# A change to a kernel

A Trainium2 kernel in raw Bass. Each change is traced through the code before it is run; then its result is given, and at the end why.

## The inputs

The reference program's inputs, by name, type and shape:

~~~text
x: float32 [50000, 96]
src: int32 [50000]
dst: int32 [50000]
edge_attr_32: float32 [50000, 32]
L0_gnn_W: float32 [96, 96]
L0_gnn_b: float32 [96]
L1_gnn_W1_msg: float32 [96, 96]
L1_gnn_W1_edge: float32 [32, 96]
L1_gnn_W1_root: float32 [96, 96]
L1_gnn_b1: float32 [96]
L1_gnn_W2_msg: float32 [96, 96]
L1_gnn_W2_edge: float32 [32, 96]
L1_gnn_W2_root: float32 [96, 96]
L1_gnn_b2: float32 [96]
L2_gnn_W: float32 [96, 96]
L2_gnn_b: float32 [96]
L3_gnn_W: float32 [96, 96]
L3_gnn_att_src: float32 [96]
L3_gnn_att_dst: float32 [96]
L3_gnn_bias: float32 [96]
~~~

## The kernel

This version passes the check below. Parts that the changes do not touch are left out, as marked.

~~~python
import numpy as np
import concourse.bass as bass
from concourse import mybir
from contextlib import ExitStack
F32 = mybir.dt.float32
I32 = mybir.dt.int32
F16 = mybir.dt.float16
ALU = mybir.AluOpType
ACT = mybir.ActivationFunctionType
D = 96
DE = 32
Q = 8
N_NODES = 50000
N_EDGES = 50000
RAW = 8
LATE = 43
K = 391
KP = K + K % 2
NP = 128 * K
EP = NP
NCH = (K + Q - 1) // Q
FIX = K
TR = EP + 128
YW = D + 2
COUNT, ROW = D, D + 1
BITS = 9
BIG = 1.0e38
FAR = 1 << 20
WHOLE = 1.5 * (1 << 23)
LN_EPS = 1e-5
MSG_EPS = 1e-7
LEAK = 0.01
LEAK_ATT = 0.2
LATE_COL = (NCH - 1) * Q
# ... lines 35 to 37 left out
class Stage(ExitStack):
    def __init__(self, nc):
        super().__init__()
        self.nc, self.sems = nc, []
    def sem(self, name):
        self.sems.append(self.enter_context(self.nc.semaphore(name)))
        return self.sems[-1]
def tiles(c):
    return min(Q, K - c * Q) if c < NCH else 1
def cols(c):
    first = c * Q if c < NCH else FIX
    return slice(first, first + tiles(c))
def rows(table, c):
    if c < NCH:
        return table[0:EP, :].rearrange("(p k) d -> p k d", p=128)[:, cols(c), :]
    return table[EP:TR, :].rearrange("(p k) d -> p k d", k=1)
STARTS = [b * Q for b in range(NCH - 1)] + [NCH * Q - 8, NCH * Q - 4, K, K + 1]
NL = len(STARTS) - 2
def width(c):
    return STARTS[c + 1] - STARTS[c]
def span(c):
    return slice(STARTS[c], STARTS[c + 1])
def part_of(table, c):
    if c < NL:
        return table[0:EP, :].rearrange("(p k) d -> p k d", p=128)[:, span(c), :]
    return table[EP:TR, :].rearrange("(p k) d -> p k d", k=1)
def sums_of(hist, c):
    return hist.rearrange("(p k) d -> p k d", p=128)[:, span(c), :]
def place(G, c):
    slot, first = STARTS[c] // Q % G.shape[1], STARTS[c] % Q
    return G[:, slot, first:first + width(c), :]
def fours(c):
    return sum((width(i) + 3) // 4 for i in range(c))
class Landed:
    def __init__(self, k, name, slots, first=0):
        self.first = first
        self.slots = [k.sem(f"{name}_gathered{s}") for s in range(slots)]
        self.late = [k.sem(f"{name}_late{c}") for c in range(NCH, NL)]
    def of(self, c):
        return self.slots[c % len(self.slots)] if c < NCH else self.late[c - NCH]
    def by(self, c):
        return 16 * ((c - self.first) // len(self.slots) * Q + width(c)) if c < NCH else 16 * width(c)
def entering(step):
    return range(NCH - 1, NL) if step == NCH - 1 else range(step, min(step + 1, NCH - 1))
def due(step, late):
    return [step] if 0 <= step < NL else [NL] if step == NL + late else []
def links(c, q):
    return STARTS[c] + q - c
def kept_before(s, slots):
    return sum(c % slots == s for c in range(NCH - 1))
def select_head(dve, k, F, tile, w):
    dve.tensor_scalar(F[:, 0, 0:w], F[:, 0, 0:w], k.head_early[:, 0:1], None, ALU.mult)
    dve.drain()
    for c in range(NCH - 1, NL):
        for q in range(width(c)):
            at = STARTS[c] + q
            dve.scalar_tensor_tensor(F[:, 0, 0:w], tile(c)[:, q, 0:w], k.dead[:, at:at + 1], F[:, 0, 0:w],
                                     ALU.mult, ALU.add)
            dve.drain()
def make_pick(dve, k):
    for q in range(K - LATE_COL):
        dve.tensor_scalar(k.pick[:, q, :], k.ident[:, :], k.dead[:, LATE_COL + q:LATE_COL + q + 1], None, ALU.mult)
def pick_head(pe, k, out, tile, w, begun):
    for c in range(NCH - 1, NL):
        for q in range(width(c)):
            at = STARTS[c] + q
            last = pe.matmul(out, k.pick[:, at - LATE_COL, :], tile(c)[:, q, 0:w],
                             start=not begun and at == LATE_COL, stop=at == K - 1)
    return last
def rounds(n, s, of):
    return (n - s + of - 1) // of
def clear(sp, sems):
    numbers = sorted(s.num for s in sems)
    firsts = [n for n in numbers if n - 1 not in numbers]
    lasts = [n for n in numbers if n + 1 not in numbers]
    for first, last in zip(firsts, lasts):
        sp.sem_clear(range(first, last + 1))
def turn(pe, psum, tile_of, n, ident):
    for q in range(n):
        last = pe.transpose(psum[0:D, q * 128:(q + 1) * 128], tile_of(q), ident[:, :])
    return last
def split(dve, v, hi, lo, t, ti):
    dve.tensor_scalar(t, v, 0.5, 1.0 / K, ALU.add, ALU.mult)
    dve.drain()
    dve.tensor_copy(ti, t)
    dve.drain()
    dve.tensor_copy(hi, ti)
    dve.drain()
    dve.tensor_tensor(lo, hi, t, ALU.is_gt)
    dve.drain()
    dve.tensor_tensor(hi, hi, lo, ALU.subtract)
    dve.drain()
    return dve.scalar_tensor_tensor(lo, hi, float(-K), v, ALU.mult, ALU.add)
def norm_stats(dve, tile_of, n, st, mv, u, done):
    for q in range(n):
        dve.bn_stats(st[:, q, :], tile_of(q))
    dve.drain()
    for q in range(n):
        last = dve.bn_aggr(mv[:, u, q, :], st[:, q, :])
    last.then_inc(done, 1)
def norm_shift(dve, mv, rstd, shift, u, n, done):
    dve.scalar_tensor_tensor(shift[:, u, 0:n], mv[:, u, 0:n, 0], -1.0, rstd[:, u, 0:n],
                             ALU.mult, ALU.mult).then_inc(done, 1)
def norm_apply(act, tile_of, out_of, rstd, shift, u, n):
    for q in range(n):
        last = act.activation(out_of(q), tile_of(q), ACT.Identity, bias=shift[:, u, q:q + 1],
                              scale=rstd[:, u, q:q + 1])
    return last
def segment_kernel(nc, x, src_k, dst_ext, dst_before, starts, edge_k, W0, b0, W1m, W1e, W1r, b1, W2m, W2e, W2r, b2,
                   Wg, bg, Wa, att, ba, out):
    ctx = ExitStack()
    with ctx:
        def sb(name, shape, dt=F32):
            return ctx.enter_context(nc.sbuf_tensor(name, shape, dt))
        def sem(name):
            return ctx.enter_context(nc.semaphore(name))
        dram = lambda name, shape: nc.dram_tensor(name, shape, F32).ap()
# ... lines 155 to 167 left out
        k.before = shared[:, 0:128]
# ... lines 169 to 173 left out
        k.pid_k = sb("pid_k", [128, 1])
        k.eps = sb("eps", [128, 1])
        k.msg_eps = sb("msg_eps", [128, 1])
        k.src = sb("src", [128, K], I32)
# ... lines 178 to 185 left out
        k.through = sb("through", [D, 128])
# ... lines 187 to 194 left out
        k.O = sb("O", [128, K + 1, D])
# ... lines 196 to 206 left out
def numbering(nc, k, stage, src_k, dst_ext, x, xraw):
    exact = lambda c: 4 if c % 5 == 1 else 3
    ctx = ExitStack()
    with ctx:
        def sb(name, shape, dt=F32):
            return ctx.enter_context(nc.sbuf_tensor("nu_" + name, shape, dt))
        def ps(name):
            return ctx.enter_context(nc.psum_tensor("nu_" + name, [128, 512], F32))
        def sem(name):
            return stage.sem("nu_" + name)
# ... lines 217 to 239 left out
        E = sb("E", [128, K])
        raw = sb("raw", [128, RAW, Q, D])
        psC, psU, psO = ps("psC"), ps("psU"), ps("psO")
        table = nc.dram_tensor("nu_table", (NP + K, 1), F32).ap()
# ... lines 244 to 312 left out
        def _(dve):
            dve.memset(k.eps[:, :], LN_EPS)
            dve.memset(k.msg_eps[:, :], MSG_EPS)
            dve.wait_ge(k.dst_in, 32)
# ... lines 317 to 340 left out
            def amounts():
                dve.memset(g[:, :], 0.0)
                dve.tensor_tensor(fp[:, :], k.pid_k[:, :], offs[:, :], ALU.subtract)
                dve.tensor_tensor(t[:, :], k.next_same[:, :], lasts[:, :], ALU.mult)
                dve.drain()
                dve.tensor_copy(first_free[:, :], fp[:, :]).then_inc(start_known, 1)
                dve.tensor_copy(amount[:, 0, :], t[:, :])
                dve.drain()
            def compress(b):
                step, a, z = 1 << b, amount[:, b % 2, :], amount[:, (b + 1) % 2, :]
                dve.tensor_scalar(moved[:, b, :], a, 31 - b, 31, ALU.logical_shift_left, ALU.arith_shift_right)
                dve.drain()
                dve.scalar_tensor_tensor(z, moved[:, b, :], -1, a, ALU.bitwise_xor, ALU.bitwise_and)
                dve.drain()
                dve.copy_predicated(z[:, 0:K - step], moved[:, b, step:K], a[:, step:K])
                dve.drain()
# ... lines 357 to 392 left out
        def _(act):
            act.wait_ge(consts, 7)
            act.wait_ge(keyed, 1)
            for c in range(NCH):
                if c >= 2:
                    act.wait_ge(tallied, c - 1)
                for q in range(exact(c), tiles(c)):
                    made = act.activation(hot_lo[:, c % 2, q, :], k.iota_lo[:, :], ACT.Sign,
                                          bias=from_lo[:, c * Q + q:c * Q + q + 1])
                made.then_inc(upto_ready, 1)
        @block.tensor
# ... lines 404 to 419 left out
def entry(nc, k, stage, x, dst_before, starts, xs):
    RING = 8
    HOT = 4
    NHOT = (K + HOT - 1) // HOT
    YRING = 4
    HELD_BACK = 36
    TILES = RAW * Q
    GROUPS = TILES // HOT
    LOOKS = 3
    ctx = ExitStack()
    with ctx:
        def sb(name, shape, dt=F32):
            return ctx.enter_context(nc.sbuf_tensor("en_" + name, shape, dt))
        def ps(name, banks=1):
            return ctx.enter_context(nc.psum_tensor("en_" + name, [128, banks * 512], F32))
        def sem(name):
            return stage.sem("en_" + name)
# ... lines 437 to 449 left out
        after = sb("after", [128, 128])
# ... lines 451 to 463 left out
        width = 2 * HOT * KP
# ... lines 465 to 492 left out
        floored = sem("floored")
        rooted = sem("rooted")
        placed_rows = sem("placed_rows")
        x_in = [sem(f"x_in{u}") for u in range(YRING)]
# ... lines 497 to 507 left out
            def load(c):
                u = c % YRING
                if c >= YRING:
                    sp.wait_ge(x_out[u], 16 * (c // YRING))
                sp.dma_start(y[:, u, 0:tiles(c), 0:D], rows(x, c)).then_inc(x_in[u], 16)
# ... lines 513 to 540 left out
        def _(dve):
# ... lines 542 to 608 left out
            def write_table(i, values):
                dve.tensor_copy(ti[:, 0:K], values)
                dve.drain()
                dve.tensor_scalar(low_bits[:, :], ti[:, 0:K], 255, None, ALU.bitwise_and)
                dve.drain()
                dve.tensor_copy(table[:, i, 1, 0:K], low_bits[:, :])
                dve.tensor_tensor(table[:, i, 0, 0:K], values, low_bits[:, :], ALU.subtract).then_inc(tabled, 1)
            def look(n):
                i, tile = n // TILES, n % TILES
                dve.wait_ge(spread, n + 1)
                dve.scalar_tensor_tensor(picked[:, n % LOOKS, 0:K], k.iota_lo[:, 0:K], s_lo[:, tile:tile + 1], psL[n % 2][:, 0:K],
                                         ALU.is_equal, ALU.mult, accum_out=found[:, i, tile:tile + 1])\
                   .then_inc(looked, 1)
            dve.memset(y[:, :, :, COUNT:COUNT + 1], 1.0)
            dve.scalar_tensor_tensor(k.hrow[:, :], k.pid[:, :], float(LATE_COL), dcol[:, :], ALU.mult, ALU.add)
            dve.scalar_tensor_tensor(k.carry_from[:, :], ends[:, 0, :], k.dstf[:, K - 1:K], k.before[:, :],
# ... lines 625 to 642 left out
            write_table(0, s_hi[:, :])
            dve.wait_ge(rooted, 1)
            dve.reciprocal(factor, inv_out[:, :])
            dve.wait_ge(tallied, NHOT + 1)
            dve.reciprocal(t[:, 0:K], psB[:, 0:K])
            dve.drain()
            dve.tensor_tensor(t[:, 0:K], t[:, 0:K], psA[:, 0:K], ALU.mult)
# ... lines 650 to 668 left out
            dve.wait_ge(raw_rooted, 1)
            dve.reciprocal(k.raw_factor[:, :], found[:, 0, :])
            dve.tensor_copy(k.src[:, 0:TILES], found[:, 1, :])
        @block.scalar
        def _(act):
            act.wait_ge(keyed, 1)
            for c in range(NHOT + 1):
                u, n = c % 2, hots(c)
                if c < NHOT:
                    if c >= 2:
                        act.wait_ge(s_tallied, c - 1)
                    for q in range(n):
                        made = act.activation(hot_s_lo[:, u, q, :], k.iota_lo[:, :], ACT.Sign,
                                              bias=s_from[:, c * HOT + q:c * HOT + q + 1])
                    made.then_inc(s_signs, 1)
                act.wait_ge(hot, c + 1)
                act.activation(hot_hi_p[:, u, 0:n, :], hot_hi[:, u, 0:n, :], ACT.Copy,
                               scale=k.pid[:, :] if c < NHOT else 128.0).then_inc(weighted_p, 1)
                if c < GROUPS:
                    act.wait_ge(src_turned, c + 1)
                    act.activation(turned_hi[:, c * HOT * 128:(c + 1) * HOT * 128], psT[:, :], ACT.Copy)\
                       .then_inc(src_copied, 1)
            act.wait_ge(floored, 1)
            act.activation(inv_out[:, :], s_hi[:, :], ACT.Sqrt).then_inc(rooted, 1)
            act.wait_ge(placed_rows, 1)
            for c in range(NCH):
# ... lines 695 to 698 left out
                if c == TILES // LOOKS + 4:
                    act.wait_ge(looked, TILES)
                    act.activation(found[:, 0, :], found[:, 0, :], ACT.Sqrt).then_inc(raw_rooted, 1)
        @block.tensor
        def _(pe):
# ... lines 704 to 720 left out
                                         start=c + q == 0, stop=c * HOT + q == K - 1)
                    done.then_inc(s_tallied, 1)
                pe.wait_ge(weighted_p, c + 1)
                pe.wait_ge(weighted_lo, c + 1)
                for q in range(n):
                    pe.matmul(psA[:, 0:KP], hot_hi_p[:, u, q, :], hot_lo[:, u, q, :], start=first and q == 0, stop=final)
                for q in range(n):
                    done = pe.matmul(psB[:, 0:KP], hot_hi[:, u, q, :], hot_lo[:, u, q, :],
                                     start=first and q == 0, stop=final)
                done.then_inc(tallied, 1)
            pe.wait_ge(src_copied, GROUPS)
            for i in range(2 * TILES):
                if i % TILES == 0:
                    pe.wait_ge(tabled, i // TILES + 1)
                if i >= 2:
                    pe.wait_ge(looked, i - 1)
                tile = i % TILES
                for part in range(2):
                    done = pe.matmul(psL[i % 2][:, 0:KP], turned_hi[:, tile * 128:(tile + 1) * 128],
                                     table[:, i // TILES, part, :], start=part == 0, stop=part == 1)
                done.then_inc(spread, 1)
def layer0(nc, k, stage, old, x, xraw, xs, hist, t1, r1, W0, b0, Wm, Wr, b):
    SLOTS = 4
    HALF = Q // 2
    ctx = ExitStack()
    with ctx:
        def sb(name, shape, dt=F32):
            return ctx.enter_context(nc.sbuf_tensor("l0_" + name, shape, dt))
        def ps(name, banks):
            return ctx.enter_context(nc.psum_tensor("l0_" + name, [128, banks * 512], F32))
        def sem(name):
            return stage.sem("l0_" + name)
        w0 = sb("w0", [D, D])
        b0r = sb("b0r", [128, D])
        no_head = sb("no_head", [128, 1])
        w = sb("w", [D + 1, 2 * D])
        G = sb("G", [128, SLOTS, Q, YW])
        F = sb("F", [128, 1, YW])
        inv = sb("inv", [128, 4, Q])
        st = sb("st", [128, Q, 6])
        mv = sb("mv", [128, 2, Q, 2])
        rstd = sb("rstd", [128, 2, Q])
        shift = sb("shift", [128, 2, Q])
        sT = sb("sT", [D, 2, Q * 128])
        xT = sb("xT", [D + 1, 2, Q * 128])
        tr_out = sb("tr_out", [128, 2, Q, 2 * D])
        psS, psX, psN, psP = ps("psS", 1), ps("psX", 1), ps("psN", 2), ps("psP", 4)
        N = psN[:, :].rearrange("p (q d) -> p q d", q=Q)
        P = psP[:, :].rearrange("p (b d) -> p b d", b=4)
        sums = psN[:, 512:512 + ROW]
        weights = sem("weights")
        gathered = Landed(k, "l0", SLOTS, RAW)
        raw_in = [sem(f"raw_in{s}") for s in range(SLOTS)]
        placed = [k.sem(f"l0_placed{c}") for c in range(LATE, NCH + 1)]
        kept = [sem(f"kept{s}") for s in range(SLOTS)]
        headed = k.sem("l0_headed")
        ready = sem("ready")
        chained = sem("chained")
        linked = sem("linked")
        carried = sem("carried")
        counted = sem("counted")
        turned_s = sem("turned_s")
        copied_s = sem("copied_s")
        mixed = sem("mixed")
        joined = sem("joined")
        measured = sem("measured")
        rooted = sem("rooted")
        factored = sem("factored")
        normed = sem("normed")
        turned_x = sem("turned_x")
        copied_x = sem("copied_x")
        multiplied = sem("multiplied")
        taken = sem("taken")
        stored = [sem(f"stored{u}") for u in range(2)]
        tile = lambda c: place(G, c) if c < NL else F[:, :, :]
        parts = lambda c: [range(a, min(a + HALF, width(c))) for a in range(0, width(c), HALF)]
        LAST = NL + 2
        block = ctx.enter_context(nc.Block())
        @block.sync
        def _(sp):
            clear(sp, old.sems)
            sp.dma_start(w0[:, :], W0).then_inc(weights, 16)
            sp.dma_start(w[0:D, 0:D], Wm).then_inc(weights, 16)
# ... lines 804 to 807 left out
            def load_raw(c):
                s = c % SLOTS
                if c >= SLOTS:
                    sp.wait_ge(turned_s, fours(c - SLOTS + 1))
                    sp.wait_ge(counted, c - SLOTS + 1)
                    sp.wait_ge(chained, c - SLOTS + 2)
                    sp.wait_ge(kept[s], 16 * (c // SLOTS))
                sp.dma_start(tile(c)[:, :, 0:D], raw_rows[:, c, :, :]).then_inc(raw_in[s], 16)
# ... lines 816 to 832 left out
        def _(pool):
# ... lines 834 to 839 left out
            for c in range(RAW, NL):
                s = c % SLOTS
                if SLOTS <= c < NCH:
                    pool.wait_ge(turned_s, fours(c - SLOTS + 1))
                    pool.wait_ge(counted, c - SLOTS + 1)
                    pool.wait_ge(chained, c - SLOTS + 2)
                    pool.wait_ge(kept[s], 16 * (c // SLOTS))
# ... lines 847 to 856 left out
        def _(dve):
            dve.memset(w[D:D + 1, 0:D], 0.0)
            dve.memset(xT[D:D + 1, :, :], 1.0).then_inc(ready, 1)
            make_pick(dve, k)
            dve.wait_ge(weights, 80)
            def chain(c):
                S = tile(c)
                if c < RAW:
                    dve.wait_ge(raw_in[c % SLOTS], 16 * (c // SLOTS + 1))
                    dve.memset(S[:, :, COUNT:YW], 1.0)
                    dve.tensor_tensor(S[:, :, 0:D], S[:, :, 0:D],
                                      k.raw_factor[:, span(c)].unsqueeze(2).to_broadcast([128, Q, D]), ALU.mult)
                else:
                    dve.wait_ge(gathered.of(c), gathered.by(c))
                    dve.tensor_copy(k.src[:, span(c)], S[:, :, ROW])
                dve.drain()
                for q in range(width(c)):
                    at = STARTS[c] + q
                    if at:
                        if q and at > 1:
                            dve.wait_ge(linked, links(c, q - 1))
                        before = S[:, q - 1, 0:ROW] if q else tile(c - 1)[:, width(c - 1) - 1, 0:ROW]
                        done = dve.scalar_tensor_tensor(S[:, q, 0:ROW], before, k.cont[:, at:at + 1],
                                                        S[:, q, 0:ROW], ALU.mult, ALU.add)
                        done.then_inc(linked if q < width(c) - 1 else chained, 1)
            def close():
                dve.wait_ge(headed, 16)
                dve.wait_ge(carried, 1)
                dve.scalar_tensor_tensor(F[:, 0, 0:ROW], F[:, 0, 0:ROW], k.head_early[:, 0:1], sums,
                                         ALU.mult, ALU.add).then_inc(chained, 1)
            def join(c):
                u, n, v = c % 2, width(c), inv[:, c % 4, 0:width(c)]
                block = STARTS[c] // Q if c < NL else NCH
                if c == NL or STARTS[c] % Q == 0:
                    if block < LATE:
                        early = k.early_placed
                        dve.wait_ge(early[block % len(early)], 128 * (block // len(early)) + 16 * tiles(block))
                    else:
                        dve.wait_ge(placed[block - LATE], 16 * tiles(block))
                    for q in range(0, tiles(block), 2):
                        a, n2 = cols(block).start + q, min(2, tiles(block) - q)
                        dve.tensor_tensor(k.O[:, a:a + n2, :], k.O[:, a:a + n2, :],
                                          b0r[:, :].unsqueeze(1).to_broadcast([128, n2, D]), ALU.add)
                dve.wait_ge(counted, c + 1)
                dve.reciprocal(v, v)
                dve.drain()
                if c < NL:
                    dve.tensor_tensor(v, v, k.lastok[:, span(c)], ALU.mult)
                    dve.drain()
                dve.wait_ge(mixed, c + 1)
                for q in range(n):
                    at = STARTS[c] + q
                    last = dve.scalar_tensor_tensor(k.O[:, at, :], N[:, q, 0:D], inv[:, c % 4, q:q + 1],
                                                    k.O[:, at, :], ALU.mult, ALU.add)
                last.then_inc(joined, 1)
                dve.drain()
                norm_stats(dve, lambda q: k.O[:, STARTS[c] + q, :], n, st, mv, u, measured)
            def factors(c):
                u, n = c % 2, width(c)
                dve.wait_ge(rooted, c + 1)
                dve.reciprocal(rstd[:, u, 0:n], rstd[:, u, 0:n])
                dve.drain()
                norm_shift(dve, mv, rstd, shift, u, n, factored)
            for t in range(LAST + 1):
                if t < NCH:
                    chain(t)
                if 1 <= t < NL + 2:
                    join(t - 1)
                    factors(t - 1)
                if t == NCH - 1:
                    for c in range(NCH, NL):
                        chain(c)
                if t == NCH:
                    close()
            dve.tensor_scalar(no_head[:, :], k.has_dead[:, :], -float(FAR), float(FAR), ALU.mult, ALU.add)
            dve.scalar_tensor_tensor(k.nidx[:, 0:K], k.dead[:, :], float(FAR), k.nidx[:, 0:K], ALU.mult, ALU.add)
            dve.drain()
            dve.tensor_tensor(k.nidx[:, FIX:FIX + 1], no_head[:, :], k.nidx[:, FIX:FIX + 1], ALU.add)
        @block.scalar
        def _(act):
            def count(c):
                act.wait_ge(chained, c + 1)
                if c >= 4:
                    act.wait_ge(joined, c - 3)
                act.activation(inv[:, c % 4, 0:width(c)], tile(c)[:, :, COUNT], ACT.Sqrt).then_inc(counted, 1)
            def root(c):
                u, n = c % 2, width(c)
                act.wait_ge(measured, c + 1)
                act.activation(rstd[:, u, 0:n], mv[:, u, 0:n, 1], ACT.Sqrt, bias=k.eps[:, :]).then_inc(rooted, 1)
            def apply(c):
                act.wait_ge(factored, c + 1)
                own = lambda q: k.O[:, STARTS[c] + q, :]
                norm_apply(act, own, own, rstd, shift, c % 2, width(c)).then_inc(normed, 1)
            def copy(c, i, psum, to, turned, multiplied, copied):
                part = parts(c)[i]
                lanes = slice(part[0] * 128, (part[-1] + 1) * 128)
                act.wait_ge(turned, fours(c) + i + 1)
                if c >= 2:
                    act.wait_ge(multiplied, c - 1)
                act.activation(to[0:D, c % 2, lanes], psum[0:D, 0:len(part) * 128], ACT.Copy).then_inc(copied, 1)
            def take(c):
                u = c % 2
                act.wait_ge(multiplied, c + 1)
                if c >= 2:
                    act.wait_ge(stored[u], 32 * (c // 2))
                if width(c) > 1:
                    to = tr_out[:, u, :, :].rearrange("p (b q) d -> p b (q d)", b=4)
                    for a in range(0, (width(c) + 1) // 2, 2):
                        z = min(a + 2, (width(c) + 1) // 2)
                        last = act.activation(to[:, a:z, :], P[:, a:z, 0:4 * D], ACT.Copy)
                    last.then_inc(taken, 1)
                else:
                    act.activation(tr_out[:, u, 0, :], P[:, 0, 0:2 * D], ACT.Copy).then_inc(taken, 1)
            act.wait_ge(ready, 1)
            for t in range(LAST + 1):
                for i in range(2):
                    if t >= 2 and i < len(parts(t - 2)):
                        copy(t - 2, i, psX, xT, turned_x, multiplied, copied_x)
                    if t < NL + 1 and i < len(parts(t)):
                        copy(t, i, psS, sT, turned_s, mixed, copied_s)
                if t < NL + 1:
                    count(t)
                if 1 <= t < NL + 2:
                    root(t - 1)
                    apply(t - 1)
                if t >= 2:
                    take(t - 2)
        @block.tensor
        def _(pe):
            pe.wait_ge(ready, 1)
            pe.wait_ge(weights, 80)
            def turn_half(c, i, psum, tile_of, copied, turned):
                part = parts(c)[i]
                if c + i:
                    pe.wait_ge(copied, fours(c) + i)
                turn(pe, psum, lambda q: tile_of(part[q]), len(part), k.ident).then_inc(turned, 1)
            def turn_s(c, i):
                pe.wait_ge(chained, c + 1)
                turn_half(c, i, psS, lambda q: tile(c)[:, q, 0:D], copied_s, turned_s)
            def turn_x(c, i):
                pe.wait_ge(normed, c + 1)
                turn_half(c, i, psX, lambda q: k.O[:, STARTS[c] + q, :], copied_x, turned_x)
            def mix(c):
                pe.wait_ge(copied_s, fours(c + 1))
                if c >= 1:
                    pe.wait_ge(joined, c)
                for q in range(width(c)):
                    last = pe.matmul(N[:, q, 0:D], sT[:, c % 2, q * 128:(q + 1) * 128], w0[:, :], start=True, stop=True)
                last.then_inc(mixed, 1)
            def multiply(c):
                pe.wait_ge(copied_x, fours(c + 1))
                if c >= 1:
                    pe.wait_ge(taken, c)
                for q in range(width(c)):
                    last = pe.matmul(P[:, q // 2, q % 2 * 2 * D:(q % 2 + 1) * 2 * D],
                                     xT[:, c % 2, q * 128:(q + 1) * 128], w[:, :], start=True, stop=True)
                last.then_inc(multiplied, 1)
# ... lines 1014 to 1028 left out
def layer1(nc, k, stage, old, name, table, root_rows, hist, edge_k, We, to, node):
    first = name == "a"
    SLOTS = 4
    HELD = 3
    PACK = Q // 2
    ctx = ExitStack()
    with ctx:
        def sb(tag, shape, dt=F32):
            return ctx.enter_context(nc.sbuf_tensor(f"l1{name}_{tag}", shape, dt))
        def ps(tag, banks):
            return ctx.enter_context(nc.psum_tensor(f"l1{name}_{tag}", [128, banks * 512], F32))
        def sem(tag):
            return stage.sem(f"l1{name}_{tag}")
        we = sb("we", [PACK * DE, PACK * D])
        G = sb("G", [128, SLOTS, Q, D])
        F = sb("F", [128, 1, D])
        R = sb("R", [128, HELD, Q, D])
# ... lines 1046 to 1048 left out
        if first:
# ... lines 1050 to 1054 left out
            P = psP[:, :].rearrange("p (q d) -> p q d", q=Q)
            leaked = psT[:, :].rearrange("p (q d) -> p q d", q=Q)[:, :, 0:D]
        else:
            st = sb("st", [128, Q, 6])
            mv = sb("mv", [128, 2, Q, 2])
            lg = sb("lg", [128, 2, Q])
            rstd = sb("rstd", [128, 2, Q])
            shift = sb("shift", [128, 2, Q])
            m, leaked = (ps(tag, 2)[:, :].rearrange("p (q d) -> p q d", q=Q)[:, :, 0:D] for tag in ("psM", "psL"))
            t_out = sb("t_out", [128, 2, Q, 2 * D])
        WAYS = 1 if first else 2
        psE = [ps(f"psE{u}", 2) for u in range(WAYS)]
        E = [half[:, :].rearrange("p (q d) -> p q d", q=Q) for half in psE]
# ... lines 1068 to 1089 left out
        else:
            measured, rooted, factored, normed = sem("measured"), sem("rooted"), sem("factored"), sem("normed")
            relued, exped, weighted = sem("relued"), sem("exped"), sem("weighted")
        tile = lambda c: place(G, c) if c < NL else F[:, :, :]
        V = lambda c: E[STARTS[c] // Q % WAYS][:, STARTS[c] % Q:STARTS[c] % Q + width(c), 0:D]
        LAST = NL + 1
# ... lines 1096 to 1107 left out
            def load(c):
                for h in range(2) if c < NCH else []:
                    if c >= 1:
                        sp.wait_ge(edged, 2 * (c - 1) + h + 1)
                    sp.dma_start(edge[:, h, :], edge_k[c, h]).then_inc(edge_in[h], 16)
                if c >= HELD:
                    sp.wait_ge(turned if first else joined, c - HELD + 1)
                sp.dma_start(R[:, c % HELD, 0:width(c), :], part_of(root_rows, c)).then_inc(rows_in[c % HELD], 16)
            def store(c):
                u, n = c % 2, width(c)
                if first:
                    sp.wait_ge(taken_t, c + 1)
                    sp.dma_start(part_of(to[0], c), t_out[:, u, 0:n, :]).then_inc(stored[u], 16)
                    sp.wait_ge(taken_r, c + 1)
                    sp.dma_start(part_of(to[1], c), r_out[:, u, 0:n, :]).then_inc(stored[u], 16)
                else:
                    sp.wait_ge(weighted, c + 1)
                    sp.dma_start(part_of(to[0], c), t_out[:, u, 0:n, :]).then_inc(stored[u], 16)
            def keep(h):
                sp.wait_ge(chained, h + 1)
                sp.dma_start(sums_of(hist, h), tile(h)).then_inc(kept[STARTS[h] // Q % SLOTS], 16)
# ... lines 1129 to 1158 left out
        def _(dve):
# ... lines 1160 to 1164 left out
            def chain(c):
                S = tile(c)
# ... lines 1167 to 1201 left out
            def join(c):
# ... lines 1203 to 1220 left out
                else:
# ... lines 1222 to 1224 left out
                    dve.drain()
                    norm_stats(dve, lambda q: k.O[:, STARTS[c] + q, :], n, st, mv, c % 2, measured)
            def factors(c):
                dve.wait_ge(rooted, c + 1)
                norm_shift(dve, mv, rstd, shift, c % 2, width(c), factored)
            def weigh(c):
                u, n = c % 2, width(c)
                dve.wait_ge(exped, c + 1)
                dve.scalar_tensor_tensor(t_out[:, u, 0:n, D:2 * D], m[:, 0:n, :], MSG_EPS, t_out[:, u, 0:n, 0:D],
                                         ALU.add, ALU.mult).then_inc(weighted, 1)
# ... lines 1235 to 1254 left out
        def _(act):
            if not first:
                act.preload_act_table_set("natural_log_exp_and_others")
            act.wait_ge(ready, 1)
            def copy(c):
                act.wait_ge(turned, c + 1)
                if c >= 1:
                    act.wait_ge(multiplied, c)
                act.activation(xT[0:D, 0:width(c) * 128], psT[0:D, 0:width(c) * 128], ACT.Copy).then_inc(copied, 1)
            def take(c):
                u, n = c % 2, width(c)
                act.wait_ge(multiplied, c + 1)
                if c >= 2:
                    act.wait_ge(stored[u], 32 * (c // 2))
                act.activation(t_out[:, u, 0:n, :], P[:, 0:n, 0:D], ACT.Copy).then_inc(taken_t, 1)
                act.activation(r_out[:, u, 0:n, :], P[:, 0:n, D:2 * D], ACT.Copy).then_inc(taken_r, 1)
            def root(c):
                u, n = c % 2, width(c)
                act.wait_ge(measured, c + 1)
                act.activation(lg[:, u, 0:n], mv[:, u, 0:n, 1], ACT.Ln, bias=k.eps[:, :])
                act.drain()
                act.activation(rstd[:, u, 0:n], lg[:, u, 0:n], ACT.Exp, scale=-0.5).then_inc(rooted, 1)
            def apply(c):
                u, n = c % 2, width(c)
                act.wait_ge(factored, c + 1)
                own = lambda q: k.O[:, STARTS[c] + q, :]
                norm_apply(act, own, own, rstd, shift, u, n).then_inc(normed, 1)
                act.drain()
                if c >= 1:
                    act.wait_ge(weighted, c)
                act.activation(m[:, 0:n, :], k.O[:, span(c), :], ACT.Relu).then_inc(relued, 1)
                act.drain()
                if c >= 2:
                    act.wait_ge(stored[u], 16 * (c // 2))
                act.activation(t_out[:, u, 0:n, 0:D], m[:, 0:n, :], ACT.Exp, bias=k.msg_eps[:, :]).then_inc(exped, 1)
            for t in range(LAST + 1):
                if first:
# ... lines 1292 to 1319 left out
            def close():
                pe.wait_ge(chained, NL)
                pe.transpose(psE[0][0:D, 0:128], tile(NL - 1)[:, width(NL - 1) - 1, :], k.ident[:, :]).then_inc(ends_turned, 1)
                pick_head(pe, k, psE[0][:, 512:512 + D], tile, D, False).then_inc(picked, 1)
                pe.wait_ge(ends_chained, 1)
                pe.transpose(psE[0][:, 128:128 + D], chain_out[:, 0:128], k.ident[0:D, 0:D]).then_inc(carried, 1)
            def turn_rows(c):
                pe.wait_ge(joined, c + 1)
                if c >= 1:
                    pe.wait_ge(copied, c)
                turn(pe, psT, lambda q: R[:, c % HELD, q, :], width(c), k.ident).then_inc(turned, 1)
            def multiply(c):
                pe.wait_ge(copied, c + 1)
                if c >= 1:
                    pe.wait_ge(taken_r, c)
                for q in range(width(c)):
                    last = pe.matmul(P[:, q, 0:2 * D], xT[:, q * 128:(q + 1) * 128], w[:, :], start=True, stop=True)
                last.then_inc(multiplied, 1)
# ... lines 1338 to 1347 left out
def layer2(nc, k, stage, old, table, hist, t4, Wg, bg, Wa, att, ba):
    SLOTS = 3
    W2 = 2 * D
    ctx = ExitStack()
    with ctx:
        def sb(name, shape, dt=F32):
            return ctx.enter_context(nc.sbuf_tensor("l2_" + name, shape, dt))
        def ps(name, banks):
            return ctx.enter_context(nc.psum_tensor("l2_" + name, [128, banks * 512], F32))
        def sem(name):
            return stage.sem("l2_" + name)
# ... lines 1359 to 1362 left out
        G = sb("G", [128, SLOTS, Q, W2])
        F = sb("F", [128, 1, W2])
        inv = sb("inv", [128, 2, Q, D])
        vT = sb("vT", [D + 1, Q * 128])
        xT = sb("xT", [D + 1, Q * 128])
        st = sb("st", [128, Q, 6])
        mv = sb("mv", [128, 2, Q, 2])
        lg = sb("lg", [128, 2, Q])
        rstd = sb("rstd", [128, 2, Q])
        shift = sb("shift", [128, 2, Q])
        t_out = sb("t_out", [128, 2, Q, D + 2])
        psT, psX, psN, psP = ps("psT", 2), ps("psX", 2), ps("psN", 2), ps("psP", 2)
        N = psN[:, :].rearrange("p (q d) -> p q d", q=Q)
        W4 = D + 2
        PACK = 5
# ... lines 1378 to 1381 left out
        def parts(n):
            return [(0, min(n, PACK), P0)] + ([(PACK, n, P1)] if n > PACK else [])
# ... lines 1384 to 1399 left out
        measured = sem("measured")
        rooted = sem("rooted")
        factored = sem("factored")
        normed = sem("normed")
# ... lines 1404 to 1410 left out
        LATE = 0
        LAST = NL + LATE + 5
# ... lines 1413 to 1450 left out
        def _(dve):
# ... lines 1452 to 1458 left out
            def chain(c):
                S = tile(c)
# ... lines 1461 to 1471 left out
            def close():
                dve.wait_ge(headed, 16)
                dve.wait_ge(carried, 1)
                dve.scalar_tensor_tensor(F[:, 0, :], F[:, 0, :], k.head_early[:, 0:1], sums,
                                         ALU.mult, ALU.add).then_inc(chained, 1)
            def divide(c):
                v = shares[:, 0:width(c), :]
                dve.wait_ge(inverted, c + 1)
                dve.tensor_tensor(v, v, tile(c)[:, :, D:W2], ALU.mult)
            def join(c):
                u, n = c % 2, width(c)
                dve.drain()
                if c < NL:
                    for q in range(n):
                        at = STARTS[c] + q
                        last = dve.scalar_tensor_tensor(inv[:, u, q, :], shares[:, q, :], k.lastok[:, at:at + 1],
                                                        k.O[:, at, :], ALU.mult, ALU.add)
                else:
                    last = dve.tensor_tensor(inv[:, u, 0:n, :], shares[:, 0:n, :], k.O[:, span(c), :], ALU.add)
                last.then_inc(joined, 1)
            def add(c):
                n = width(c)
                dve.wait_ge(mixed, c + 1)
                dve.tensor_tensor(k.O[:, span(c), :], k.O[:, span(c), :], N[:, 0:n, 0:D], ALU.add).then_inc(added, 1)
            def measure(c):
                u, n = c % 2, width(c)
                dve.drain()
                norm_stats(dve, lambda q: k.O[:, STARTS[c] + q, :], n, st, mv, u, measured)
            def factors(c):
                dve.wait_ge(rooted, c + 1)
                norm_shift(dve, mv, rstd, shift, c % 2, width(c), factored)
            def take_own(c):
                dve.wait_ge(taken, c + 1)
                dve.tensor_copy(k.own[:, span(c), :], t_out[:, c % 2, 0:width(c), D:D + 2]).then_inc(taken_own, 1)
# ... lines 1506 to 1523 left out
        def _(act):
            def invert(c):
                v = shares[:, 0:width(c), :]
                act.wait_ge(chained, c + 1)
                if c >= 1:
                    act.wait_ge(copied_v, c)
                act.activation(v, tile(c)[:, :, 0:D], ACT.Ln)
                act.drain()
                act.activation(v, v, ACT.Exp, scale=-1.0).then_inc(inverted, 1)
            def copy_v(c):
                act.wait_ge(turned_v, c + 1)
                if c >= 1:
                    act.wait_ge(mixed, c)
                act.activation(vT[0:D, 0:width(c) * 128], psT[0:D, 0:width(c) * 128], ACT.Copy).then_inc(copied_v, 1)
            def root(c):
                u, n = c % 2, width(c)
                act.wait_ge(measured, c + 1)
                act.activation(lg[:, u, 0:n], mv[:, u, 0:n, 1], ACT.Ln, bias=k.eps[:, :])
                act.drain()
                act.activation(rstd[:, u, 0:n], lg[:, u, 0:n], ACT.Exp, scale=-0.5).then_inc(rooted, 1)
            def apply(c):
                act.wait_ge(factored, c + 1)
                own = lambda q: k.O[:, STARTS[c] + q, :]
                norm_apply(act, own, own, rstd, shift, c % 2, width(c)).then_inc(normed, 1)
            def copy_x(c):
                act.wait_ge(turned_x, c + 1)
                if c >= 1:
                    act.wait_ge(multiplied, c)
                act.activation(xT[0:D, 0:width(c) * 128], psX[0:D, 0:width(c) * 128], ACT.Copy).then_inc(copied_x, 1)
            def take(c):
                u, n = c % 2, width(c)
                act.wait_ge(multiplied, c + 1)
                if c >= 2:
                    act.wait_ge(stored[u], 16 * (c // 2))
                    act.wait_ge(taken_own, c - 1)
                for a, z, P in parts(n):
                    last = act.activation(t_out[:, u, a:z, :], P[:, 0:z - a, :], ACT.Copy)
                last.then_inc(taken, 1)
            act.preload_act_table_set("natural_log_exp_and_others")
            act.wait_ge(ready, 2)
            for t in range(LAST + 1):
# ... lines 1565 to 1577 left out
        def _(pe):
# ... lines 1579 to 1584 left out
            def turn_v(c):
                pe.wait_ge(joined, c + 1)
                if c >= 1:
                    pe.wait_ge(copied_v, c)
                turn(pe, psT, lambda q: inv[:, c % 2, q, :], width(c), k.ident).then_inc(turned_v, 1)
            def mix(c):
                pe.wait_ge(copied_v, c + 1)
                if c >= 1:
                    pe.wait_ge(added, c)
                for q in range(width(c)):
                    last = pe.matmul(N[:, q, 0:D], vT[:, q * 128:(q + 1) * 128], wg[:, :], start=True, stop=True)
                last.then_inc(mixed, 1)
            def turn_x(c):
                pe.wait_ge(normed, c + 1)
                if c >= 1:
                    pe.wait_ge(copied_x, c)
                turn(pe, psX, lambda q: k.O[:, STARTS[c] + q, :], width(c), k.ident).then_inc(turned_x, 1)
            def multiply(c):
                pe.wait_ge(copied_x, c + 1)
                if c >= 1:
                    pe.wait_ge(taken, c)
                for a, z, P in parts(width(c)):
                    for q in range(a, z):
                        last = pe.matmul(P[:, q - a, :], xT[:, q * 128:(q + 1) * 128], w4[:, :],
                                         start=True, stop=True)
                last.then_inc(multiplied, 1)
# ... lines 1611 to 1623 left out
def layer3(nc, k, stage, t4, hist, out):
    SLOTS = 4
    W3 = D + 1
    SCORE, TOP = D, D + 1
    ctx = ExitStack()
    with ctx:
        def sb(name, shape, dt=F32):
            return ctx.enter_context(nc.sbuf_tensor("l3_" + name, shape, dt))
        def ps(name):
            return ctx.enter_context(nc.psum_tensor("l3_" + name, [128, 512], F32))
        def sem(name):
            return stage.sem("l3_" + name)
        G = sb("G", [128, SLOTS, Q, YW])
        F = sb("F", [128, 1, YW])
        H = sb("H", [128, 2, Q, YW])
# ... lines 1639 to 1652 left out
        X = sb("X", [128, 128])
        XT = sb("XT", [128, 128])
        fixed_top = sb("fixed_top", [128, 4])
        e_out = sb("e_out", [128, 3, Q, D])
        st = sb("st", [128, Q, 6])
        mv = sb("mv", [128, 2, Q, 2])
        rstd = sb("rstd", [128, 2, Q])
        shift = sb("shift", [128, 2, Q])
        psR, psX, psF, psK = ps("psR"), ps("psX"), ps("psF"), ps("psK")
        ex = psK[:, 0:2 * 4 * Q].rearrange("p (u i q) -> p u i q", u=2, i=4)
        share = psK[:, 2 * 4 * Q:2 * 6 * Q].rearrange("p (u i q) -> p u i q", u=2, i=2)
        psY = ctx.enter_context(nc.psum_tensor("l3_psY", [128, 1024], F32))
        psB = ctx.enter_context(nc.psum_tensor("l3_psB", [128, 1024], F32))
# ... lines 1666 to 1688 left out
        measured = sem("measured")
        rooted = sem("rooted")
        factored = sem("factored")
        normed = sem("normed")
        scattered = [k.sem(f"l3_scattered{u}") for u in range(2)]
        tile = lambda c: place(G, c) if c < NL else F[:, :, :]
        LAST = NL + 1
        block = ctx.enter_context(nc.Block())
        @block.sync
        def _(sp):
            for t in range(NL + 2):
                if t < NL + 1:
                    if t >= 2:
                        sp.wait_ge(mixed, t - 1)
                    sp.dma_start(H[:, t % 2, 0:width(t), :], part_of(t4, t)).then_inc(rows_in[t % 2], 16)
                c = t - 1
                if 0 <= c < NCH - 1:
                    sp.wait_ge(chained, c + 1)
                    sp.dma_start(sums_of(hist, c), tile(c)).then_inc(kept[STARTS[c] // Q % SLOTS], 16)
        @block.gpsimd
        def _(pool):
            def gather(c):
                s = c % SLOTS
                if SLOTS <= c < NCH:
                    pool.wait_ge(joined, c - SLOTS + 1)
                    pool.wait_ge(chained, c - SLOTS + 2)
                    pool.wait_ge(kept[s], 16 * (c // SLOTS))
                for q in range(width(c)):
                    at = STARTS[c] + q
                    pool.indirect_dma_start(tile(c)[:, q, :], None, t4,
                                            bass.IndirectOffsetOnAxis(k.src[:, at:at + 1], 0))\
                        .then_inc(gathered.of(c), 16)
            def head():
                for s in range(SLOTS):
                    pool.wait_ge(kept[s], 16 * kept_before(s, SLOTS))
                pool.indirect_dma_start(F[:, 0, :], None, hist, bass.IndirectOffsetOnAxis(k.hrow[:, 0:1], 0))\
                    .then_inc(headed, 16)
            def scatter(c):
                u = c % 2
                pool.wait_ge(normed, c + 1)
                for q in range(width(c)):
                    at = STARTS[c] + q
                    pool.indirect_dma_start(out, bass.IndirectOffsetOnAxis(k.nidx[:, at:at + 1], 0),
                                            k.O[:, at, :], None, bounds_check=NP - 1,
                                            oob_is_err=False).then_inc(scattered[u], 16)
# ... lines 1734 to 1743 left out
        def _(dve):
# ... lines 1745 to 1760 left out
            def score(c):
                u, at, n = c % 2, STARTS[c], width(c)
                S = tile(c)
# ... lines 1764 to 1781 left out
            def compare(c):
                u, n = c % 2, width(c)
                dve.tensor_tensor(mx[:, u, 0:n], dd[:, u, 2, 0:n], own_score[:, span(c)], ALU.max)
                dve.drain()
                dve.tensor_tensor(dd[:, u, 2, 0:n], dd[:, u, 2, 0:n], mx[:, u, 0:n], ALU.subtract)
                dve.tensor_tensor(dd[:, u, 3, 0:n], own_score[:, span(c)], mx[:, u, 0:n], ALU.subtract)\
                   .then_inc(scored, 1)
# ... lines 1789 to 1824 left out
            def close():
                dve.wait_ge(turned, 1)
                dve.tensor_copy(XT[:, :], psX[:, 0:128]).then_inc(copied, 1)
                dve.wait_ge(carried, 1)
                dve.wait_ge(exped, NL + 1)
                dve.scalar_tensor_tensor(F[:, 0, 0:W3], F[:, 0, 0:W3], diag[:, 0:1], psF[:, 0:W3],
                                         ALU.mult, ALU.add).then_inc(chained, 1)
                dve.drain()
            def weigh(c):
# ... lines 1834 to 1839 left out
                dve.drain()
                dve.reciprocal(total[:, 0:n], total[:, 0:n])
                dve.drain()
                dve.tensor_tensor(share[:, u, :, 0:n], ex[:, u, 2:4, 0:n],
                                  total[:, 0:n].unsqueeze(1).to_broadcast([128, 2, n]), ALU.mult)\
                   .then_inc(weighed, 1)
            def join(c):
                u, n = c % 2, width(c)
                shared = lambda i: share[:, u, i, 0:n].unsqueeze(2).to_broadcast([128, n, D])
                mine = e_out[:, c % 3, 0:n, :]
                dve.drain()
                dve.tensor_tensor(neighbours[:, 0:n, :], tile(c)[:, :, 0:D], shared(0), ALU.mult)
                if c >= 3:
                    dve.wait_ge(normed, c - 2)
                dve.wait_ge(rows_in[u], 16 * (c // 2 + 1))
                dve.tensor_tensor(mine, H[:, u, 0:n, 0:D], shared(1), ALU.mult).then_inc(mixed, 1)
                dve.drain()
                dve.tensor_tensor(mine, neighbours[:, 0:n, :], mine, ALU.add).then_inc(joined, 1)
            def measure(c):
                u, n = c % 2, width(c)
                dve.wait_ge(tanhed, c + 1)
                dve.tensor_tensor(e_out[:, c % 3, 0:n, :], tanhs[:, 0:n, :], k.O[:, span(c), :], ALU.add)\
                   .then_inc(summed, 1)
                dve.drain()
                norm_stats(dve, lambda q: e_out[:, c % 3, q, :], n, st, mv, u, measured)
            def factors(c):
                u, n = c % 2, width(c)
                dve.wait_ge(rooted, c + 1)
                dve.reciprocal(rstd[:, u, 0:n], rstd[:, u, 0:n])
                dve.drain()
                norm_shift(dve, mv, rstd, shift, u, n, factored)
            for t in range(LAST + 1):
                if t < NL:
# ... lines 1873 to 1885 left out
        def _(act):
            def exps(c):
                u, n = c % 2, width(c)
                act.wait_ge(scored, c + 1)
                if c >= 2:
                    act.wait_ge(weighed, c - 1)
                act.activation(ex[:, u, :, 0:n], dd[:, u, :, 0:n], ACT.Exp).then_inc(exped, 1)
            def close():
                u = NL % 2
                act.wait_ge(maxed, 1)
                act.activation(X[:, :], X[:, :], ACT.Exp, bias=fixed_top[:, 2:3]).then_inc(weighted, 1)
                act.activation(diag[:, 0:1], fixed_top[:, 3:4], ACT.Exp)
                act.wait_ge(scored, NL + 1)
                act.wait_ge(weighed, NL - 1)
                act.activation(ex[:, u, 2:4, 0:1], dd[:, u, 2:4, 0:1], ACT.Exp).then_inc(exped, 1)
            def tanh(c):
                u, n = c % 2, width(c)
                act.wait_ge(joined, c + 1)
                if c >= 1:
                    act.wait_ge(summed, c)
                act.activation(tanhs[:, 0:n, :], e_out[:, c % 3, 0:n, :], ACT.Tanh).then_inc(tanhed, 1)
            def root(c):
                u, n = c % 2, width(c)
                act.wait_ge(measured, c + 1)
                act.activation(rstd[:, u, 0:n], mv[:, u, 0:n, 1], ACT.Sqrt, bias=k.eps[:, :]).then_inc(rooted, 1)
            def apply(c):
                u, n = c % 2, width(c)
                act.wait_ge(factored, c + 1)
                norm_apply(act, lambda q: e_out[:, c % 3, q, :], lambda q: k.O[:, STARTS[c] + q, :], rstd, shift, u, n)\
                    .then_inc(normed, 1)
            for t in range(LAST + 1):
# ... lines 1917 to 1926 left out
        def _(pe):
            pe.wait_ge(fixed_ready, 1)
            pe.matmul(psR[:, 0:1], k.carry_into[:, :], fixed[:, :], start=True, stop=True).then_inc(started, 1)
            pe.wait_ge(diagonal, 1)
            pe.matmul(psR[:, 128:256], ones[:, :], diag[:, :], start=True, stop=True).then_inc(spread_top, 1)
            pe.wait_ge(weighted, 1)
            pe.transpose(psX[:, 0:128], X[:, :], k.ident[:, :]).then_inc(turned, 1)
            pe.wait_ge(copied, 1)
            pe.wait_ge(chained, NL)
            pe.matmul(psF[:, 0:W3], XT[:, :], tile(NL - 1)[:, width(NL - 1) - 1, 0:W3], start=True, stop=True)\
              .then_inc(carried, 1)
def kernel(**inputs):
# ... lines 1939 to 1942 left out
    def put(name, array):
        arrays[name] = np.ascontiguousarray(array)
        return nc.dram_tensor(name, arrays[name].shape, mybir.dt.from_np(arrays[name].dtype),
                              kind="ExternalInput").ap()
# ... lines 1947 to 1965 left out
    out = nc.dram_tensor("out", (NP, D), F32, kind="ExternalOutput").ap()
# ... lines 1967 to 1970 left out
~~~

## The check

Each version is built for the chip and then run in the instruction-level simulator with its race detector on. The run must end, and the outputs must be finite and agree with the reference within bounds. A version can fail by a data race, a semaphore race, a deadlock, NaN or inf, wrong values, a read of memory that it has not written, or a refusal by the build. The simulator fills memory that was never written with NaN and refuses most reads of bytes that still belong to an earlier tile.

## Change 1, to the kernel above

~~~diff
--- before.py
+++ after.py
@@ -759,6 +759,7 @@
         inv = sb("inv", [128, 4, Q])
         st = sb("st", [128, Q, 6])
         mv = sb("mv", [128, 2, Q, 2])
+        lg = sb("lg", [128, 4, Q])
         rstd = sb("rstd", [128, 2, Q])
         shift = sb("shift", [128, 2, Q])
         sT = sb("sT", [D, 2, Q * 128])
@@ -898,11 +899,9 @@
                         dve.tensor_tensor(k.O[:, a:a + n2, :], k.O[:, a:a + n2, :],
                                           b0r[:, :].unsqueeze(1).to_broadcast([128, n2, D]), ALU.add)
                 dve.wait_ge(counted, c + 1)
-                dve.reciprocal(v, v)
-                dve.drain()
                 if c < NL:
                     dve.tensor_tensor(v, v, k.lastok[:, span(c)], ALU.mult)
-                    dve.drain()
+                dve.drain()
                 dve.wait_ge(mixed, c + 1)
                 for q in range(n):
                     at = STARTS[c] + q
@@ -914,8 +913,6 @@
             def factors(c):
                 u, n = c % 2, width(c)
                 dve.wait_ge(rooted, c + 1)
-                dve.reciprocal(rstd[:, u, 0:n], rstd[:, u, 0:n])
-                dve.drain()
                 norm_shift(dve, mv, rstd, shift, u, n, factored)
             for t in range(LAST + 1):
                 if t < NCH:
@@ -938,11 +935,15 @@
                 act.wait_ge(chained, c + 1)
                 if c >= 4:
                     act.wait_ge(joined, c - 3)
-                act.activation(inv[:, c % 4, 0:width(c)], tile(c)[:, :, COUNT], ACT.Sqrt).then_inc(counted, 1)
+                act.activation(lg[:, c % 2, 0:width(c)], tile(c)[:, :, COUNT], ACT.Ln)
+                act.drain()
+                act.activation(inv[:, c % 4, 0:width(c)], lg[:, c % 2, 0:width(c)], ACT.Exp, scale=-0.5).then_inc(counted, 1)
             def root(c):
                 u, n = c % 2, width(c)
                 act.wait_ge(measured, c + 1)
-                act.activation(rstd[:, u, 0:n], mv[:, u, 0:n, 1], ACT.Sqrt, bias=k.eps[:, :]).then_inc(rooted, 1)
+                act.activation(lg[:, 2 + u, 0:n], mv[:, u, 0:n, 1], ACT.Ln, bias=k.eps[:, :])
+                act.drain()
+                act.activation(rstd[:, u, 0:n], lg[:, 2 + u, 0:n], ACT.Exp, scale=-0.5).then_inc(rooted, 1)
             def apply(c):
                 act.wait_ge(factored, c + 1)
                 own = lambda q: k.O[:, STARTS[c] + q, :]
@@ -967,6 +968,7 @@
                     last.then_inc(taken, 1)
                 else:
                     act.activation(tr_out[:, u, 0, :], P[:, 0, 0:2 * D], ACT.Copy).then_inc(taken, 1)
+            act.preload_act_table_set("natural_log_exp_and_others")
             act.wait_ge(ready, 1)
             for t in range(LAST + 1):
                 for i in range(2):
~~~

### Trace

1. The diff, hunk by hunk.
- Hunk 1: adds `lg = sb("lg", [128, 4, Q])` in `layer0`, fp32, 4*8*4 = 128 bytes per partition.
- Hunk 2 (`join`): removes `dve.reciprocal(v, v)` and its drain; the drain after the `lastok` product moves out of the `if`. Touches `inv`, `k.lastok`, `k.O`.
- Hunk 3 (`factors`): removes the reciprocal of `rstd` and its drain before `norm_shift`. Touches `rstd`, `mv`, `shift`.
- Hunk 4 (`count`, `root`): Sqrt becomes Ln, drain, Exp with scale -0.5. Count uses `lg` slots 0 and 1, root uses slots 2 and 3. `counted` and `rooted` now ride on the Exp.
- Hunk 5: adds `act.preload_act_table_set("natural_log_exp_and_others")` before the wait on `ready`.

2. Arithmetic. Old: Sqrt(count), then reciprocal, giving count^-0.5. New: exp(-0.5*ln(count)), the same value. For `rstd`, exp(-0.5*ln(var+eps)) equals 1/sqrt(var+eps). Count 1 gives ln 0 and exp 1; count 4 gives 0.5. Both removed reciprocals are replaced, neither is left doubled. The Trainium skill, "ScalarE: Activation LUTs", puts the error of exp at hundreds of ULP at most, around 1e-5 relative, which is small beside ordinary bounds; the bound of the check is not printed. `layer1` "b" and `layer2` already form `rstd` in this way.

3. Can Ln meet a zero or a negative? For c < 8, `dve.memset(S[:, :, COUNT:YW], 1.0)` sets the count to 1 before chaining. For gathered tiles the column comes from a table whose COUNT column is `dve.memset(y[:, :, :, COUNT:COUNT + 1], 1.0)`. Chaining adds `before * cont`, so with a 0/1 `cont` the count stays at least 1. At c = NL the value is F's count times `head_early` plus `sums`. A zero there would have given sqrt 0, reciprocal inf in the passing arithmetic as well, then `N * inf` into `k.O`, and that column goes through `turn_x`. The new path also gives inf for zero (ln to -inf, exp to inf), so it admits no bad value that the old path avoided. The variance is non-negative and `k.eps` is 1e-5, written in `numbering`.

4. Shapes and legality. `tile(c)[:, :, COUNT]` is [128, width(c)], and `lg[:, c % 2, 0:width(c)]` matches. The widths: tile 0 has 8; from c = 48 the starts are 384, 388, 390 depending on the list: NCH = 49, so STARTS ends in 384, 388, 391, 392, giving widths 4, 3, 1 with NL = 50. At c = 50 the source is F, [128, 1], and width(50) = 1. The Exp reads and writes 8, 4, 3 or 1 columns alike. All operands are SBUF fp32 on ScalarE, which may read and write them. `root` reads `mv[:, u, 0:n, 1]`, strided, as before.

5. First read of `lg` bytes. Each Exp reads exactly the slot and width that the Ln just in front wrote, with `act.drain()` between. Is that read ordered? The PSUM page of the Trainium skill says that drain waits for the engine to go fully idle, so the Ln has landed. No unwritten byte is read.

6. Reuse of `lg`. Count c = 0 uses slot 0, c = 1 slot 1, c = 2 slot 0 again. Between Exp of count(0) and Ln of count(2), ScalarE runs count(1) with its drain and root(0) with its drain. Root slots: root(0) slot 2, root(1) slot 3, root(2) slot 2, with drains of count(2) and root(1) between. At the tail, c = 50: count(50) uses slot 0 and root(50) slot 2, again separated. Count and root never share a slot. No other engine touches `lg`.

7. Tile release. `load_raw` and the gather wait `counted` for c-SLOTS+1 before refilling a slot. For c = 4 the wait is `counted` >= 1. The tile is now read by the Ln, which has no increment. The Exp starts after the drain, and its completion makes the increment, so `counted` = 1 implies the read of tile 0 is over. Middle trip c = 20: `counted` >= 17 covers tile 16 likewise. The number of increments per c stays one, so no threshold shifts.

8. `inv` slots. Exp writes `inv[:, c % 4]` after the earlier `act.wait_ge(joined, c - 3)`, hence after join(c-4): for c = 4, `joined` >= 1. That increment sits on the last read of `inv` in join(0), and the `lastok` write precedes it with a drain. `dve.wait_ge(counted, c + 1)` then orders the DVE's in-place product behind Exp(c).

9. The moved drain in `join`. For c < 50 the order is: the optional `k.O` bias additions, product into `v`, drain, wait `mixed`, then `scalar_tensor_tensor` reads `inv` and `k.O`. The single drain covers both the additions and the product. For c = 50 there is no product; the unconditional drain still covers the `k.O` addition at column 391. Does anything lack the drain lost from between reciprocal and product? The product's inputs are now `inv` from ScalarE, guarded by `counted`, and `k.lastok` from an earlier stage. Nothing DVE-written remains that needed it.

10. `factors` without its drain. `norm_shift` reads `mv` mean, written by `bn_aggr` on the same engine, and only the last `bn_aggr` increments `measured`. The VectorE page of the Trainium skill warns that a same-engine read after write needs a semaphore or an intervening op. Here `rooted` >= c+1 follows the Exp, which follows `act.wait_ge(measured, c + 1)`, so the last `bn_aggr` has completed; the earlier ones entered before it in the strict FIFO. ScalarE's own read of all n variances rests on the same increment. `rstd` comes from the Exp that raises `rooted`. Closed by `dve.wait_ge(rooted, c + 1)`.

11. Rewrites of `rstd`, `shift` and `mv`. `norm_shift(c)` overwrites the shift last read by apply(c-2); root(c) is after apply(c-2) on ScalarE, and its drain now completes those reads before `rooted` rises. Exp of root(2) overwrites `rstd` slot 0: the DVE read in factors(0) is covered by apply(0)'s wait on `factored` 1, and apply(0)'s own reads by the drains since. `apply` reads the new `rstd` after `factored`, which follows `rooted`, so the Exp has landed. `bn_aggr` of c+2 overwrites `mv`: the Ln reading it finished before `rooted` c+1, and the `norm_shift` read is followed by drains in the later `join`.

12. Deadlock. No wait is added or moved across a wait; the drains look only at their own engine. The increments per trip remain one each for `counted`, `rooted` and `factored`. The order of `count`, `root`, `apply` in each trip is unchanged, so no new cycle can form.

13. Table set. ScalarE in `layer0` now uses Copy, Identity, Ln and Exp; no Sqrt remains. The skill states that this named set holds exp and ln, and copy and identity appear in every set. `layer2` makes the same call in the same place.

14. Space. Growth is 128 bytes. The printed large items are O 150528, G 12544, sT and xT 16384, tr_out 12288, and small stage buffers near 2500; the `k` tensors are partly left out, so the total cannot be formed. PSUM stays at 1+1+2+4 = 8 banks.

15. Weighing. No fault follows from the printed lines. The riskiest new access is `norm_shift` reading `mv` and `rstd` with no drain in front, closed by `dve.wait_ge(rooted, c + 1)` behind the Exp. The residue is the unseen SBUF total with 128 more bytes, and the accuracy of the exp/ln pair. The forecast is a pass.

Verdict before the run: it passes the check (chance of passing: 88 in 100).

### Result

The version passed the check.

## Why change 1 passed

A near version failed with a data race:

~~~text
RaceCondition: Single-core race (core 0)
READ(O) without proper synchronization with prior op WRITE(O) which is DVE instruction #3040, but this READ is only synchronized with DVE instructions through #3038.
Prior Instruction I-11262 : DVE TensorTensor wait:S[l0_placed49]>=16 out=[dt.float32@O_set+37536:[[37632, 128], [1, 96]]] in=[dt.float32@O_set+37536:[[37632, 128], [1, 96]], dt.float32@l0_b0r_set:[[96, 128], [1, 96]]] op=AluOpType.add 
[cut]
~~~

From that version to this one:

~~~diff
--- before.py
+++ after.py
@@ -902,5 +902,5 @@
                 if c < NL:
                     dve.tensor_tensor(v, v, k.lastok[:, span(c)], ALU.mult)
-                    dve.drain()
+                dve.drain()
                 dve.wait_ge(mixed, c + 1)
                 for q in range(n):
~~~

The weakest place is `join(50)`, the fixed column. There the DVE adds `b0r` into `k.O` at column 391, and `scalar_tensor_tensor` then reads that column on the same engine. Since `c < NL` is false, the `lastok` product is skipped. The old kernel was protected by the unconditional `dve.drain()` after `dve.reciprocal(v, v)`, which this change removes. The new unconditional `dve.drain()` before `dve.wait_ge(mixed, c + 1)` takes its place.

The near version kept that drain inside `if c < NL:`. Its message names a TensorTensor add waiting on `l0_placed49` and writing `O_set+37536`, which is 391 * 96. The reader, cut from the message, is likely the `scalar_tensor_tensor` of `join(50)`. The waits on `counted` and `mixed` follow ScalarE and TensorE work that never depends on this add, so they do not order it. For c below 50 the drain after the product covers both the product and the bias adds.

The rule comes from the message and from the Trainium skill's VectorE page: queue order does not make a same-engine read after write safe. The other removed drain, in `factors`, is replaced by `rooted`, which follows `measured`. Chip behaviour was not run.

The trace in hindsight. The forecast was right. Step 9 decided it: it took c = 50 separately and found the unconditional drain covering the `k.O` addition at column 391. Step 4 is false where it says "the starts are 384, 388, 390"; they are 384, 388, 391, and its widths 4, 3, 1 are right. Step 10 closed the drain lost in `factors` through `rooted` and `measured`, and steps 6 and 7 closed `lg` reuse and tile release. The result settles the two open doubts, SBUF space for 128 more bytes and the accuracy of Ln with Exp, for this check. Step 14 rested on `k` tensors that are left out, and it said so.

To carry over. When a producer moves to another engine and its drain goes away, list every same-engine write that the drain also covered, and test the iteration that skips the conditional branch, here c = NL.
